# A change to a kernel

A Trainium2 kernel in Tile for eight cores. Each change is traced through the code before it is run; then its result is given, and at the end why.

## The inputs

From the reference program:

~~~python
kernel_name = 'mk_seq_preln_d1_jaxref_r8_046dd5'
~~~

The reference program's inputs, by name, type and shape, before any split over the cores:

~~~text
L0_attn_hidden_states: bfloat16 [8, 512, 256]
L0_attn_q_w: bfloat16 [2048, 256]
L0_attn_q_b: bfloat16 [2048]
L0_attn_k_w: bfloat16 [2048, 256]
L0_attn_k_b: bfloat16 [2048]
L0_attn_v_w: bfloat16 [2048, 256]
L0_attn_v_b: bfloat16 [2048]
L0_attn_a_w: bfloat16 [16, 256]
L0_attn_a_b: bfloat16 [16]
L0_attn_b_w: bfloat16 [16, 256]
L0_attn_b_b: bfloat16 [16]
L0_attn_og_w: bfloat16 [2048, 256]
L0_attn_o_w: bfloat16 [256, 2048]
L0_attn_o_b: bfloat16 [256]
L0_ffn_w_fc: bfloat16 [640, 256]
L0_ffn_w_proj: bfloat16 [256, 640]
~~~

## The kernel

This version passes the check below.

~~~python
import concourse.bass as bass
import concourse.tile as tile
from concourse import mybir
from concourse.masks import make_identity
F32 = mybir.dt.float32
BF16 = mybir.dt.bfloat16
AF = mybir.ActivationFunctionType
ALU = mybir.AluOpType
NH, D, H, L = 16, 128, 256, 512
NT = L // 128
HF = 640
NF = HF // 128
BLOCKS = [(0, 1), (2,), (3,)]
NB = len(BLOCKS)
LN_EPS = 1e-5
NORM_EPS2 = float(D) * 1e-24
def input_shard_spec():
    return {"L0_attn_hidden_states": (("core_a", "core_b", "hbm"), None, None)}
def kernel(tc, ins, outs):
    nc = tc.nc
    x_d = ins["L0_attn_hidden_states"][0]
    out_d = outs[0]
    import contextlib
    with contextlib.ExitStack() as es:
        cst = es.enter_context(tc.sbuf_pool(name="cst", bufs=1))
        wk = es.enter_context(tc.sbuf_pool(name="wk", bufs=4))
        ps = es.enter_context(tc.psum_pool(name="ps", bufs=4))
        dr = es.enter_context(tc.tile_pool(name="dr", bufs=1, space=bass.MemoryType.DRAM))
        def mm(shape, dtype=F32, name="mm"):
            return ps.tile(shape, dtype, tag="mm", name=name)
        def opb(c, shape, name="op"):
            return ps.tile(shape, F32, tag=f"op{c}", name=name, bufs=1)
        ET = mybir.EngineType
        es.enter_context(tc.manual_schedule(engines={ET.PE, ET.Activation, ET.DVE, ET.Pool, ET.SP}))
        xt = cst.tile([128, NT, H], BF16, name="xt")
        xv = x_d.rearrange("(t p) f -> p t f", p=128)
        nc.sync.dma_start(out=xt[:, 0:2, :], in_=xv[:, 0:2, :])
        nc.scalar.dma_start(out=xt[:, 2:4, :], in_=xv[:, 2:4, :])
        qkb_row = cst.tile([32, D], BF16, name="qkb_row")
        nc.scalar.dma_start(out=qkb_row[0:16, :], in_=ins["L0_attn_q_b"][:].rearrange("(h d) -> h d", d=D))
        nc.scalar.dma_start(out=qkb_row[16:32, :], in_=ins["L0_attn_k_b"][:].rearrange("(h d) -> h d", d=D))
        wT = {}
        for nm in ("q", "k", "v", "og"):
            wT[nm] = cst.tile([128, 2, NH * D], BF16, name=f"w{nm}T")
        bwT = cst.tile([128, 2, NH], BF16, name="bwT")
        owT = cst.tile([128, NH, H], BF16, name="owT")
        fcT = cst.tile([128, 2, HF], BF16, name="fcT")
        pjT = cst.tile([128, NF, H], BF16, name="pjT")
        vb = cst.tile([128, NH * D], BF16, name="vb")
        ob = cst.tile([128, H], BF16, name="ob")
        bb = cst.tile([128, NH], BF16, name="bb")
        def wload(nm, g):
            sl = slice(g * 512, (g + 1) * 512)
            nc.sync.dma_start_transpose(out=wT[nm][:, :, sl], in_=ins[f"L0_attn_{nm}_w"][sl, :])
        def wrest(nm):
            dst, src = {"ow": (owT, "L0_attn_o_w"), "fc": (fcT, "L0_ffn_w_fc"), "pj": (pjT, "L0_ffn_w_proj"),
                        "bw": (bwT, "L0_attn_b_w")}[nm]
            nc.sync.dma_start_transpose(out=dst[:], in_=ins[src][:, :])
        wload("q", 0)
        wload("k", 0)
        wrest("bw")
        nc.sync.dma_start(out=bb[:], in_=ins["L0_attn_b_b"][:].partition_broadcast(128))
        for g in range(1, 4):
            wload("q", g)
            wload("k", g)
        wload("v", 0)
        wload("og", 0)
        nc.sync.dma_start(out=vb[:], in_=ins["L0_attn_v_b"][:].partition_broadcast(128))
        nc.sync.dma_start(out=ob[:], in_=ins["L0_attn_o_b"][:].partition_broadcast(128))
        wrest("fc")
        wrest("pj")
        wrest("ow")
        late = [lambda: (wload("og", 1), wload("v", 1)), lambda: (wload("og", 2), wload("v", 2)),
                lambda: (wload("og", 3), wload("v", 3)), lambda: None]
        wz = cst.tile([128, 512], BF16, name="wz")
        nc.vector.memset(wz[:], 0.0)
        eps_t = cst.tile([128, 1], F32, name="eps_t")
        nc.vector.memset(eps_t[:], LN_EPS)
        ones_c = cst.tile([128, 1], BF16, name="ones_c")
        nc.vector.memset(ones_c[:], 1.0)
        ones_f = cst.tile([128, 128], F32, name="ones_f")
        nc.gpsimd.memset(ones_f[:], 1.0)
        ptz = [cst.tile([128, 8, 128], BF16, name=f"pt{i}") for i in range(2)]
        for one in ptz:
            nc.gpsimd.memset(one[:], 0.0)
        dummy = cst.tile([128, 1], F32, name="dummy")
        nc.scalar.activation(dummy[:], eps_t[:], AF.Sqrt)
        ident = cst.tile([128, 128], BF16, name="ident")
        make_identity(nc, ident[:])
        mask = cst.tile([128, 64], BF16, name="mask")
        nc.gpsimd.memset(mask[:], 1.0)
        for c in range(2):
            half = mask[c * 64:(c + 1) * 64, :]
            nc.gpsimd.affine_select(out=half, in_=half, compare_op=ALU.is_ge, fill=0.0, base=0,
                                    pattern=[[1, 64]], channel_multiplier=-1)
        def warm(n, cols=512):
            wps = mm([128, 512], name="warm")
            for _ in range(n):
                nc.tensor.matmul(wps[:, 0:cols], lhsT=wz[:, 0:128], rhs=wz[:, 0:cols], start=True, stop=True)
        warm(10)
        I32 = mybir.dt.int32
        def rsqrt_steps(eng, w, y, n, nm):
            ti = wk.tile([128, n], I32, name=f"nt{nm}", bufs=2)
            a = wk.tile([128, n], F32, name=f"na{nm}", bufs=2)
            eng.tensor_scalar(ti[:], w.bitcast(I32), 1, None, ALU.arith_shift_right)
            yield
            eng.tensor_scalar(y.bitcast(I32), ti[:], -1.0, 1597463007.0, ALU.mult, ALU.add)
            yield
            for _ in range(2):
                eng.tensor_tensor(a[:], y, y, ALU.mult)
                yield
                eng.scalar_tensor_tensor(a[:], a[:], -0.5, w, ALU.mult, ALU.mult)
                yield
                eng.scalar_tensor_tensor(y, a[:], 1.5, y, ALU.add, ALU.mult)
                yield
        def normalize(eng, dst, src, mean, rs):
            if eng == "act":
                nb = wk.tile([128, 1], F32, name="nb")
                nc.vector.scalar_tensor_tensor(nb[:], mean, -1.0, rs, ALU.mult, ALU.mult)
                nc.scalar.activation(dst, src, AF.Identity, scale=rs, bias=nb[:])
            else:
                eng.tensor_scalar(dst, src, mean, rs, ALU.subtract, ALU.mult)
        hsT = cst.tile([128, 2, L], BF16, name="hsT")
        mv1 = cst.tile([128, NT, 2], F32, name="mv1")
        rs1 = cst.tile([128, NT], F32, name="rs1")
        st1 = wk.tile([128, NT, 6], F32, name="st1", bufs=1)
        def stats(*ts):
            for t in ts:
                nc.vector.bn_stats(out=st1[:, t, :], in_=xt[:, t, :])
        def aggr(*ts):
            for t in ts:
                nc.vector.bn_aggr(out=mv1[:, t, :], in_=st1[:, t, :])
        def std(half):
            hl = slice(2 * half, 2 * half + 2)
            nc.scalar.activation(rs1[:, hl], mv1[:, hl, 1], AF.Sqrt, bias=eps_t[:])
        def rstd(half):
            hl = slice(2 * half, 2 * half + 2)
            nc.vector.reciprocal(rs1[:, hl], rs1[:, hl])
        def norm_T(t, copy):
            hs = wk.tile([128, H], BF16, name="hs1")
            normalize(nc.vector, hs[:], xt[:, t, :], mv1[:, t, 0:1], rs1[:, t:t + 1])
            tp = mm([128, 2, 128], BF16, name="tp1")
            for kb in range(2):
                nc.tensor.transpose(tp[:, kb, :], hs[:, kb * 128:(kb + 1) * 128], ident[:])
            copy(hsT[:, :, t * 128:(t + 1) * 128], tp[:])
        bps = opb(0, [128, 512], name="bps")[:].bitcast(BF16)[:, 0:32]
        nc.tensor.transpose(bps, qkb_row[:], ident[0:32, 0:32])
        qkb = cst.tile([128, 32], F32, name="qkb")
        stats(0, 1)
        aggr(0, 1)
        std(0)
        stats(2, 3)
        rstd(0)
        aggr(2, 3)
        std(1)
        norm_T(0, nc.scalar.copy)
        warm(1, 256)
        norm_T(1, nc.scalar.copy)
        rstd(1)
        warm(1, 256)
        norm_T(2, nc.scalar.copy)
        norm_T(3, nc.vector.tensor_copy)
        nc.vector.tensor_copy(qkb[:], bps)
        side = []
        pace = [1]
        def pull(n):
            for _ in range(n * pace[0]):
                ready = [one for one in side if not one[1]]
                for one in side:
                    one[1] = max(one[1] - 1, 0)
                for one in sorted(ready, key=lambda one: (one[2], one[3] == turn[0])):
                    try:
                        one[1] = next(one[0]) or 0
                        turn[0] += 1
                        one[3] = turn[0]
                        break
                    except StopIteration:
                        side.remove(one)
        turn = [1]
        def add(gen, rank=1):
            side.append([gen, 0, rank, 0])
        qT = cst.tile([128, NH, L], BF16, name="qT")
        kT = cst.tile([128, NH, L], BF16, name="kT")
        ssq = {}
        rn = cst.tile([128, 4, 2, 4, NT], F32, name="rn")
        rqd = dr.tile([64, 128], BF16, name="rqd")
        rqbc = cst.tile([128, NH, L], BF16, name="rqbc")
        sqs = {}
        K_ON_DVE = (0, 1, 2, 3, 5, 8, 11, 14)
        Q_SQ_DVE = (4, 7, 9, 12, 15)
        def qk_proj(h):
            for j, (nm, dst) in enumerate(zip("qk", (qT, kT))):
                p = (opb(j, [128, L], name="qk") if h % 3 == 2 else mm([128, L], name="qk"))[:]
                for kb in range(2):
                    nc.tensor.matmul(p, lhsT=wT[nm][:, kb, h * D:(h + 1) * D], rhs=hsT[:, kb, :],
                                     start=kb == 0, stop=kb == 1)
                bias = qkb[:, j * 16 + h:j * 16 + h + 1]
                if j == 1 and h in K_ON_DVE:
                    nc.vector.tensor_scalar(dst[:, h, :], p, bias, None, ALU.add)
                    pull(1)
                else:
                    nc.scalar.activation(dst[:, h, :], p, AF.Identity, bias=bias)
        def qk_sq(h):
            for j in (1, 0):
                dst = (qT, kT)[j]
                sq = wk.tile([128, L], BF16, name=f"sq{j}")
                eng = nc.gpsimd if j == 0 and h not in Q_SQ_DVE else nc.vector
                eng.tensor_tensor(sq[:], dst[:, h, :], dst[:, h, :], ALU.mult)
                if eng is nc.vector:
                    pull(1)
                sqs[h, j] = sq
        def qk_sums(h):
            if h % 4 == 0:
                ssq[h // 4] = ps.tile([128, 2, 4, NT], F32, name="ssq", tag="y", bufs=2)
            for j in (1, 0):
                sq = sqs.pop((h, j))
                for t in range(NT):
                    nc.tensor.matmul(ssq[h // 4][:, j, h % 4, t:t + 1], lhsT=sq[:, t * 128:(t + 1) * 128],
                                     rhs=ones_c[:], start=True, stop=True)
        bz = cst.tile([128, NT, NH], F32, name="bz")
        beta = cst.tile([128, NH, NT], F32, name="beta")
        rkb = cst.tile([128, NH, NT], F32, name="rkb")
        def norm_begin(g):
            w = wk.tile([128, 32], F32, name="nw", bufs=2)
            nc.vector.tensor_scalar(w[:], ssq[g][:].rearrange("p a h t -> p (a h t)"), NORM_EPS2, None,
                                    ALU.max)
            return w
        def norm_steps(g, w):
            y = rn[:, g, :, :, :].rearrange("p a h t -> p (a h t)")
            yield from rsqrt_steps(nc.vector, w[:], y, 32, "n")
            rqb = wk.tile([128, 16], BF16, name="rqb", bufs=2)
            nc.vector.tensor_copy(rqb[:], rn[:, g, 0, :, :].rearrange("p h t -> p (h t)"))
            nc.vector.tensor_tensor(rkb[:, g * 4:(g + 1) * 4, :], rn[:, g, 1, :, :],
                                    beta[:, g * 4:(g + 1) * 4, :], ALU.mult)
            yield 4
            rqp = mm([16, 128], BF16, name="rqp")
            nc.tensor.transpose(rqp[:], rqb[:], ident[:])
            yield 2
            rqs = wk.tile([16, 128], BF16, name="rqs", bufs=2)
            nc.vector.tensor_copy(rqs[:], rqp[:])
            nc.sync.dma_start(out=rqd[g * 16:(g + 1) * 16, :], in_=rqs[:])
            src = rqd[g * 16:(g + 1) * 16, :].rearrange("a b -> (a b)")
            nc.sync.dma_start(out=rqbc[:, g * 4:(g + 1) * 4, :].rearrange("p h l -> p (h l)"),
                              in_=src.partition_broadcast(128))
            late.pop(0)()
            yield
        def beta_logits():
            bp = mm([128, NT, NH], name="bp")
            for t in range(NT):
                for kb in range(2):
                    nc.tensor.matmul(bp[:, t, :], lhsT=hsT[:, kb, t * 128:(t + 1) * 128], rhs=bwT[:, kb, :],
                                     start=kb == 0, stop=kb == 1)
            nc.vector.tensor_tensor(bz[:], bp[:], bb[:].unsqueeze(1).to_broadcast([128, NT, NH]), ALU.add)
        def betas():
            nc.scalar.activation(beta[:].rearrange("p h t -> p t h"), bz[:], AF.Softplus)
        tern = {}
        fsc = cst.tile([128, 1], F32, name="fsc")
        def tern_steps(w, nm):
            wf = w[:].rearrange("p a b -> p (a b)")
            n = wf.shape[1]
            C = n // 5
            lo = cst.tile([128, n], BF16, name=f"lo{nm}")
            I16 = mybir.dt.int16
            nc.vector.tensor_scalar(lo[:].bitcast(I16), wf.bitcast(I16), 0x7FFF, None, ALU.bitwise_and)
            yield 3
            p = mm([128, 1], name=f"abp{nm}")
            for c in range(n // 128):
                nc.tensor.matmul(p[:], lhsT=lo[:, c * 128:(c + 1) * 128], rhs=ones_c[:], start=c == 0,
                                 stop=c == n // 128 - 1)
            yield 1
            s = cst.tile([128, 1], F32, name=f"abs{nm}")
            nc.vector.tensor_copy(s[:], p[:])
            yield 3
            p = mm([128, 1], name=f"abt{nm}")
            nc.tensor.matmul(p[:], lhsT=ones_f[:], rhs=s[:], start=True, stop=True)
            yield 1
            m = cst.tile([128, 1], F32, name=f"mean{nm}")
            nc.vector.tensor_scalar(m[:], p[:], 1.0 / (n * 128), 1e-5, ALU.mult, ALU.max)
            yield
            th = cst.tile([128, 2], F32, name=f"th{nm}")
            nc.vector.tensor_scalar(th[:, 0:1], m[:], 0.7, None, ALU.mult)
            nc.vector.tensor_scalar(th[:, 1:2], m[:], -0.7, None, ALU.mult)
            yield
            nc.vector.tensor_scalar(lo[:], wf, th[:, 1:2], None, ALU.is_lt)
            yield
            nc.vector.tensor_scalar(wf, wf, th[:, 0:1], None, ALU.is_gt)
            yield
            for c in range(5):
                cs = slice(c * C, (c + 1) * C)
                nc.gpsimd.tensor_tensor(wf[:, cs], wf[:, cs], lo[:, cs], ALU.subtract)
                yield
            tern[nm] = m
        def tern_all():
            yield from tern_steps(fcT, "fc")
            yield from tern_steps(pjT, "pj")
            nc.vector.tensor_tensor(fsc[:], tern["fc"][:], tern["fc"][:], ALU.mult)
            nc.vector.tensor_tensor(fsc[:], fsc[:], tern["pj"][:], ALU.mult)
            yield
        x1 = cst.tile([128, NT, H], F32, name="x1")
        fin = cst.tile([128, NT, H], BF16, name="fin")
        hs2T = cst.tile([128, 2, L], BF16, name="hs2T")
        items = []
        for b, tl in enumerate(BLOCKS):
            n = 8 // len(tl)
            items += [(b, list(range(h, h + n)), tl) for h in range(0, NH, n)]
        nj = len(items)
        vs, scs, pts, grs, ops, gos, ys = {}, {}, {}, {}, {}, {}, {}
        def v_piece(J, i):
            b, hl, tl = items[J]
            t = tl[i % len(tl)]
            h0 = hl[0] if len(tl) == 2 else hl[4 * i]
            p = opb(i, [128, 512], name="v")
            for kb in range(2):
                nc.tensor.matmul(p[:], lhsT=hsT[:, kb, t * 128:(t + 1) * 128],
                                 rhs=wT["v"][:, kb, h0 * D:h0 * D + 512], start=kb == 0, stop=kb == 1)
            v = wk.tile([128, 512], BF16, name="v_sb", bufs=4)
            nc.vector.tensor_tensor(v[:], p[:], vb[:, h0 * D:h0 * D + 512], ALU.add)
            for hh in range(4):
                vs[J, h0 + hh, t] = v[:, hh * D:(hh + 1) * D]
        def pairs(J):
            b, hl, tl = items[J]
            return [(h, t) for h in hl for t in tl]
        def stage_s(J):
            sp = mm([128, 8, 64], name="S")
            for n, (h, t) in enumerate(pairs(J)):
                for c in range(2):
                    tk = slice(t * 128 + c * 64, t * 128 + c * 64 + 64)
                    nc.tensor.matmul(sp[c * 64:(c + 1) * 64, n, :], lhsT=kT[:, h, tk], rhs=qT[:, h, tk],
                                     start=True, stop=True, skip_group_check=True)
            scs[J] = sp, wk.tile([128, 8, 64], BF16, name="sc", bufs=2)
        def stage_sc(J, pr):
            sp, sc = scs[J]
            for n, (h, t) in list(enumerate(pairs(J)))[pr * 4:pr * 4 + 4]:
                nc.scalar.activation(sc[:, n, :], sp[:, n, :], AF.Copy, scale=rkb[:, h, t:t + 1])
        def stage_pt(J):
            sc = scs.pop(J)[1]
            for c in range(2):
                cs = slice(c * 64, (c + 1) * 64)
                eng = nc.vector
                eng.tensor_tensor(ptz[J % 2][cs, :, cs], sc[cs, :, :],
                                  mask[cs, :].unsqueeze(1).to_broadcast([64, 8, 64]), ALU.mult)
                pull(1)
        def stage_pv(J):
            op = [opb(c, [128, 4, 128]) for c in range(2)]
            for n, (h, t) in enumerate(pairs(J)):
                nc.tensor.matmul(op[n // 4][:, n % 4, :], lhsT=vs[J, h, t], rhs=ptz[J % 2][:, n, :], start=True,
                                 stop=True)
            ops[J] = op
        def stage_og(J, pr):
            b, hl, tl = items[J]
            hl = hl[pr * len(hl) // 2:(pr + 1) * len(hl) // 2]
            tok = slice(tl[0] * 128, (tl[-1] + 1) * 128)
            N = len(tl) * 128
            p = mm([128, len(hl), N], name="og")
            for n, h in enumerate(hl):
                for kb in range(2):
                    nc.tensor.matmul(p[:, n, :], lhsT=wT["og"][:, kb, h * D:(h + 1) * D], rhs=hsT[:, kb, tok],
                                     start=kb == 0, stop=kb == 1)
            gs = wk.tile([128, len(hl), N], BF16, name=f"gs{len(tl)}", bufs=3)
            nc.scalar.activation(gs[:], p[:], AF.Silu)
            if pr == 0:
                grs[J] = wk.tile([128, 8, 128], BF16, name="gr", bufs=3)
            gr = grs[J][:, pr * 4:pr * 4 + 4, :].rearrange("p n i -> p (n i)")
            nc.gpsimd.tensor_tensor(gr.rearrange("p (h l) -> p h l", l=N), gs[:], rqbc[:, hl[0]:hl[-1] + 1, tok],
                                    ALU.mult)
        def stage_go(J, half):
            if half == 0:
                gos[J] = wk.tile([128, 8, 128], BF16, name="go", bufs=2)
            sl = slice(half * 4, half * 4 + 4)
            nc.vector.tensor_tensor(gos[J][:, sl, :], ops[J][half][:], grs[J][:, sl, :], ALU.mult)
        def stage_y(J, half):
            b, hl, tl = items[J]
            go = gos[J]
            if b not in ys:
                ys[b] = ps.tile([128, len(tl), H], F32, name="y", tag="y", bufs=2)
                for i, t in enumerate(tl):
                    nc.tensor.matmul(ys[b][:, i, :], lhsT=ident[:], rhs=xt[:, t, :], start=i == 0, stop=False,
                                     skip_group_check=True)
                    nc.tensor.matmul(ys[b][:, i, :], lhsT=ident[:], rhs=ob[:], start=False, stop=False,
                                     skip_group_check=True)
            for n, (h, t) in list(enumerate(pairs(J)))[half * 4:half * 4 + 4]:
                nc.tensor.matmul(ys[b][:, tl.index(t), :], lhsT=go[:, n, :],
                                 rhs=owT[:, h, :], start=False, stop=h == NH - 1, skip_group_check=True)
        every = [cst.tile([128, nt, 8, H], BF16, name=f"every{b}")
                 for b, nt in enumerate(map(len, BLOCKS))]
        def send(b, i):
            t = BLOCKS[b][i]
            cc.remote_dma_broadcast_einops(every[b][:, i, :, :], fin[:, t, :], remote_sem=cc.sems[t],
                                           repeat="R p f -> S p R f")
            cc.wait_inc(cc.sems[t], 16, acquire=[every[b][:, i, :, :]])
            nc.sync.dma_start(out=out_d[:, t * 128:(t + 1) * 128, :].rearrange("r p f -> p r f"),
                              in_=every[b][:, i, :, :])
        def ffn_steps(b, last):
            t0 = BLOCKS[b][0]
            tiles = range(len(BLOCKS[b]))
            nt = len(tiles)
            N = nt * 128
            c0 = (t0 + tiles[0]) * 128
            mv = wk.tile([128, nt, 2], F32, name="mv2", bufs=2)
            rs = wk.tile([128, nt], F32, name="rs2", bufs=2)
            for n, i in enumerate(tiles):
                st = wk.tile([128, 6], F32, name="st2", bufs=2)
                nc.vector.bn_stats(out=st[:], in_=ys[b][:, i, :])
                yield
                nc.vector.bn_aggr(out=mv[:, n, :], in_=st[:])
                if last:
                    nc.scalar.activation(rs[:, n:n + 1], mv[:, n, 1:2], AF.Sqrt, bias=eps_t[:])
            yield
            if last:
                nc.vector.reciprocal(rs[:], rs[:])
                yield
            else:
                w = wk.tile([128, nt], F32, name="lw", bufs=2)
                nc.vector.tensor_scalar(w[:], mv[:, :, 1], LN_EPS, None, ALU.add)
                yield
                yield from rsqrt_steps(nc.vector, w[:], rs[:], nt, "l")
                yield 1
            hss = []
            for n, i in enumerate(tiles):
                hs = wk.tile([128, H], BF16, name="hs2")
                normalize(nc.vector if last else "act", hs[:], ys[b][:, i, :], mv[:, n, 0:1], rs[:, n:n + 1])
                hss.append(hs)
                yield
            if last:
                warm(3)
            else:
                yield 6
            for n, i in enumerate(tiles):
                t = t0 + i
                tp = mm([128, 2, 128], BF16, name="tp2")
                for kb in range(2):
                    nc.tensor.transpose(tp[:, kb, :], hss[n][:, kb * 128:(kb + 1) * 128], ident[:])
                if last:
                    nc.scalar.copy(hs2T[:, :, t * 128:(t + 1) * 128], tp[:])
                else:
                    yield 1
                    nc.vector.tensor_copy(hs2T[:, :, t * 128:(t + 1) * 128], tp[:])
                nc.scalar.copy(x1[:, t, :], ys[b][:, i, :])
                yield
            if not last:
                yield 2
            f = wk.tile([128, NF, N], BF16, name="f", bufs=2)
            for c in range(NF):
                fp = mm([128, N], name="fc")
                for kb in range(2):
                    nc.tensor.matmul(fp[:], lhsT=fcT[:, kb, c * 128:(c + 1) * 128],
                                     rhs=hs2T[:, kb, c0:c0 + N], start=kb == 0, stop=kb == 1)
                r = wk.tile([128, N], BF16, name="r")
                nc.scalar.activation(r[:], fp[:], AF.Relu)
                if not last:
                    yield 2
                nc.vector.tensor_tensor(f[:, c, :], r[:], r[:], ALU.mult)
                yield
            if not last:
                yield 2
            for n, i in enumerate(tiles):
                t = t0 + i
                pp = mm([128, H], name="pj")
                for c in range(NF):
                    nc.tensor.matmul(pp[:], lhsT=f[:, c, n * 128:(n + 1) * 128], rhs=pjT[:, c, :],
                                     start=c == 0, stop=c == NF - 1)
                yield 0 if last else 2
                nc.vector.scalar_tensor_tensor(fin[:, t, :], pp[:], fsc[:], x1[:, t, :], ALU.mult, ALU.add)
                send(b, i)
                yield
        for h in range(NH + 2):
            if h < NH:
                qk_proj(h)
            if 1 <= h <= NH:
                qk_sq(h - 1)
            if h >= 2:
                qk_sums(h - 2)
                if (h - 2) % 4 == 3:
                    add(norm_steps((h - 2) // 4, norm_begin((h - 2) // 4)), 0)
            if h == 2:
                beta_logits()
            if h == 4:
                betas()
            if h == 8:
                nc.scalar.activation(dummy[:], eps_t[:], AF.Silu)
                add(tern_all())
            if h == NH - 4:
                v_piece(0, 0)
            if h == NH - 3:
                v_piece(0, 1)
            if h == NH - 2:
                stage_og(0, 0)
            if h == NH - 1:
                stage_s(0)
                stage_sc(0, 0)
                stage_sc(0, 1)
                stage_og(0, 1)
            if h == NH:
                stage_pt(0)
                stage_og(1, 0)
            pull(2)
        stage_og(1, 1)
        for J in range(nj):
            b = items[J][0]
            more = J + 1 < nj
            ahead = J + 2 < nj
            if more:
                stage_s(J + 1)
                stage_sc(J + 1, 0)
            stage_pv(J)
            stage_go(J, 0)
            pull(2)
            stage_go(J, 1)
            pull(1)
            if ahead:
                stage_og(J + 2, 0)
            if more:
                stage_sc(J + 1, 1)
            if ahead:
                stage_og(J + 2, 1)
                pull(1)
            if more:
                v_piece(J + 1, 0)
                pull(2)
                stage_pt(J + 1)
                pull(1)
                stage_y(J, 0)
                pull(2)
                v_piece(J + 1, 1)
                pull(2)
                stage_y(J, 1)
            else:
                nc.scalar.activation(dummy[:], eps_t[:], AF.Sqrt)
                stage_y(J, 0)
                stage_y(J, 1)
                warm(2)
            pull(3)
            if items[J][1][-1] == NH - 1 and more:
                if b == 0:
                    assert not late
                    cc = es.enter_context(tc.collective(replica_groups=[list(range(8))],
                                                        shared_outs=[e[:] for e in every], sems=NT))
                add(ffn_steps(b, False), b)
                pace[0] = 2
        add(ffn_steps(NB - 1, True), NB)
        pull(10000)
~~~

## The check

Each version is built for the chip and then run in the instruction-level simulator with its race detector on. The run must end, and the outputs must be finite and agree with the reference within bounds. A version can fail by a data race, a semaphore race, a deadlock, NaN or inf, wrong values, a read of memory that it has not written, or a refusal by the build. The simulator fills memory that was never written with NaN and refuses most reads of bytes that still belong to an earlier tile. Tile gives a tile its slot at its first write; tiles of one tag take their slots in the order in which the code first writes them, while other ready work may be reordered; a deadlock over slots is found when the kernel is built.

## Change 1, to the kernel above

~~~diff
--- before.py
+++ after.py
@@ -76,6 +76,8 @@
         nc.vector.memset(wz[:], 0.0)
         eps_t = cst.tile([128, 1], F32, name="eps_t")
         nc.vector.memset(eps_t[:], LN_EPS)
+        mhalf = cst.tile([128, 2], F32, name="mhalf")
+        nc.gpsimd.memset(mhalf[:], -0.5)
         ones_c = cst.tile([128, 1], BF16, name="ones_c")
         nc.vector.memset(ones_c[:], 1.0)
         ones_f = cst.tile([128, 128], F32, name="ones_f")
@@ -113,6 +115,11 @@
                 yield
                 eng.scalar_tensor_tensor(y, a[:], 1.5, y, ALU.add, ALU.mult)
                 yield
+        def rsqrt_pool(dst, src, eps):
+            n = src.shape[-1]
+            w = wk.tile([128, n], F32, name=f"rw{n}")
+            nc.gpsimd.tensor_scalar(w[:], src, eps, None, ALU.add)
+            nc.gpsimd.tensor_tensor(dst, w[:], mhalf[:, 0:n], ALU.pow)
         def normalize(eng, dst, src, mean, rs):
             if eng == "act":
                 nb = wk.tile([128, 1], F32, name="nb")
@@ -390,79 +397,76 @@
             cc.wait_inc(cc.sems[t], 16, acquire=[every[b][:, i, :, :]])
             nc.sync.dma_start(out=out_d[:, t * 128:(t + 1) * 128, :].rearrange("r p f -> p r f"),
                               in_=every[b][:, i, :, :])
-        def ffn_steps(b, last):
-            t0 = BLOCKS[b][0]
-            tiles = range(len(BLOCKS[b]))
-            nt = len(tiles)
-            N = nt * 128
-            c0 = (t0 + tiles[0]) * 128
+        ff = {}
+        def ffn_ln(b, last=False):
+            nt = len(BLOCKS[b])
             mv = wk.tile([128, nt, 2], F32, name="mv2", bufs=2)
             rs = wk.tile([128, nt], F32, name="rs2", bufs=2)
-            for n, i in enumerate(tiles):
+            for i in range(nt):
                 st = wk.tile([128, 6], F32, name="st2", bufs=2)
                 nc.vector.bn_stats(out=st[:], in_=ys[b][:, i, :])
-                yield
-                nc.vector.bn_aggr(out=mv[:, n, :], in_=st[:])
-                if last:
-                    nc.scalar.activation(rs[:, n:n + 1], mv[:, n, 1:2], AF.Sqrt, bias=eps_t[:])
-            yield
+                nc.vector.bn_aggr(out=mv[:, i, :], in_=st[:])
             if last:
+                nc.scalar.activation(rs[:], mv[:, :, 1], AF.Sqrt, bias=eps_t[:])
                 nc.vector.reciprocal(rs[:], rs[:])
-                yield
             else:
-                w = wk.tile([128, nt], F32, name="lw", bufs=2)
-                nc.vector.tensor_scalar(w[:], mv[:, :, 1], LN_EPS, None, ALU.add)
-                yield
-                yield from rsqrt_steps(nc.vector, w[:], rs[:], nt, "l")
-                yield 1
-            hss = []
-            for n, i in enumerate(tiles):
-                hs = wk.tile([128, H], BF16, name="hs2")
-                normalize(nc.vector if last else "act", hs[:], ys[b][:, i, :], mv[:, n, 0:1], rs[:, n:n + 1])
-                hss.append(hs)
-                yield
-            if last:
-                warm(3)
-            else:
-                yield 6
-            for n, i in enumerate(tiles):
-                t = t0 + i
-                tp = mm([128, 2, 128], BF16, name="tp2")
-                for kb in range(2):
-                    nc.tensor.transpose(tp[:, kb, :], hss[n][:, kb * 128:(kb + 1) * 128], ident[:])
-                if last:
-                    nc.scalar.copy(hs2T[:, :, t * 128:(t + 1) * 128], tp[:])
-                else:
-                    yield 1
-                    nc.vector.tensor_copy(hs2T[:, :, t * 128:(t + 1) * 128], tp[:])
-                nc.scalar.copy(x1[:, t, :], ys[b][:, i, :])
-                yield
-            if not last:
-                yield 2
-            f = wk.tile([128, NF, N], BF16, name="f", bufs=2)
-            for c in range(NF):
+                rsqrt_pool(rs[:], mv[:, :, 1], LN_EPS)
+            N = nt * 128
+            ff[b] = dict(mv=mv, rs=rs, hs={}, tp={}, f=wk.tile([128, NF, N], BF16, name=f"f{nt}", bufs=1))
+        def ffn_hs(b, i, eng):
+            hs = wk.tile([128, H], BF16, name="hs2")
+            normalize(eng, hs[:], ys[b][:, i, :], ff[b]["mv"][:, i, 0:1], ff[b]["rs"][:, i:i + 1])
+            ff[b]["hs"][i] = hs
+        def ffn_tp(b, i):
+            tp = mm([128, 2, 128], BF16, name="tp2")
+            for kb in range(2):
+                nc.tensor.transpose(tp[:, kb, :], ff[b]["hs"][i][:, kb * 128:(kb + 1) * 128], ident[:])
+            ff[b]["tp"][i] = tp
+        def ffn_tc(b, i, copy):
+            t = BLOCKS[b][i]
+            copy(hs2T[:, :, t * 128:(t + 1) * 128], ff[b]["tp"][i][:])
+        def ffn_x1(b, i):
+            nc.scalar.copy(x1[:, BLOCKS[b][i], :], ys[b][:, i, :])
+        def ffn_fc(b, *cs):
+            N = len(BLOCKS[b]) * 128
+            c0 = BLOCKS[b][0] * 128
+            for c in cs:
                 fp = mm([128, N], name="fc")
                 for kb in range(2):
                     nc.tensor.matmul(fp[:], lhsT=fcT[:, kb, c * 128:(c + 1) * 128],
                                      rhs=hs2T[:, kb, c0:c0 + N], start=kb == 0, stop=kb == 1)
-                r = wk.tile([128, N], BF16, name="r")
+                r = wk.tile([128, N], BF16, name=f"r{N}")
                 nc.scalar.activation(r[:], fp[:], AF.Relu)
-                if not last:
-                    yield 2
-                nc.vector.tensor_tensor(f[:, c, :], r[:], r[:], ALU.mult)
-                yield
-            if not last:
-                yield 2
-            for n, i in enumerate(tiles):
-                t = t0 + i
-                pp = mm([128, H], name="pj")
-                for c in range(NF):
-                    nc.tensor.matmul(pp[:], lhsT=f[:, c, n * 128:(n + 1) * 128], rhs=pjT[:, c, :],
-                                     start=c == 0, stop=c == NF - 1)
-                yield 0 if last else 2
-                nc.vector.scalar_tensor_tensor(fin[:, t, :], pp[:], fsc[:], x1[:, t, :], ALU.mult, ALU.add)
-                send(b, i)
-                yield
+                nc.vector.tensor_tensor(ff[b]["f"][:, c, :], r[:], r[:], ALU.mult)
+        def ffn_pj(b, i):
+            t = BLOCKS[b][i]
+            pp = mm([128, H], name="pj")
+            for c in range(NF):
+                nc.tensor.matmul(pp[:], lhsT=ff[b]["f"][:, c, i * 128:(i + 1) * 128], rhs=pjT[:, c, :],
+                                 start=c == 0, stop=c == NF - 1)
+            nc.vector.scalar_tensor_tensor(fin[:, t, :], pp[:], fsc[:], x1[:, t, :], ALU.mult, ALU.add)
+            send(b, i)
+        DV, AC = nc.vector.tensor_copy, nc.scalar.copy
+        plan = {
+            (4, 0): lambda: ffn_ln(0),
+            (4, 2): lambda: ffn_hs(0, 0, nc.vector),
+            (4, 3): lambda: ffn_hs(0, 1, "act"),
+            (4, 5): lambda: (ffn_tp(0, 0), ffn_tp(0, 1), ffn_tc(0, 0, DV), ffn_tc(0, 1, DV)),
+            (4, 6): lambda: (ffn_x1(0, 0), ffn_x1(0, 1)),
+            (4, 7): lambda: ffn_fc(0, 0),
+            (5, 1): lambda: ffn_fc(0, 1),
+            (5, 2): lambda: ffn_fc(0, 2),
+            (5, 3): lambda: ffn_fc(0, 3),
+            (5, 4): lambda: ffn_fc(0, 4),
+            (5, 6): lambda: ffn_pj(0, 0),
+            (5, 7): lambda: ffn_pj(0, 1),
+            (6, 0): lambda: ffn_ln(1),
+            (6, 4): lambda: ffn_hs(1, 0, "act"),
+            (6, 5): lambda: (ffn_tp(1, 0), ffn_tc(1, 0, DV), ffn_x1(1, 0)),
+            (6, 6): lambda: ffn_fc(1, 0, 1),
+            (6, 7): lambda: ffn_fc(1, 2, 3, 4),
+            (7, 1): lambda: ffn_pj(1, 0),
+        }
         for h in range(NH + 2):
             if h < NH:
                 qk_proj(h)
@@ -499,43 +503,50 @@
             b = items[J][0]
             more = J + 1 < nj
             ahead = J + 2 < nj
+            def slot(k, n):
+                plan.get((J, k), lambda: None)()
+                pull(n)
             if more:
                 stage_s(J + 1)
                 stage_sc(J + 1, 0)
+            slot(0, 0)
             stage_pv(J)
             stage_go(J, 0)
-            pull(2)
             stage_go(J, 1)
-            pull(1)
+            slot(1, 3)
             if ahead:
                 stage_og(J + 2, 0)
             if more:
                 stage_sc(J + 1, 1)
+            slot(2, 0)
             if ahead:
                 stage_og(J + 2, 1)
-                pull(1)
+            slot(3, 1)
             if more:
                 v_piece(J + 1, 0)
-                pull(2)
+                slot(4, 2)
                 stage_pt(J + 1)
-                pull(1)
+                slot(5, 1)
                 stage_y(J, 0)
-                pull(2)
+                slot(6, 2)
                 v_piece(J + 1, 1)
                 pull(2)
-                stage_y(J, 1)
             else:
                 nc.scalar.activation(dummy[:], eps_t[:], AF.Sqrt)
                 stage_y(J, 0)
-                stage_y(J, 1)
-                warm(2)
-            pull(3)
-            if items[J][1][-1] == NH - 1 and more:
-                if b == 0:
-                    assert not late
-                    cc = es.enter_context(tc.collective(replica_groups=[list(range(8))],
-                                                        shared_outs=[e[:] for e in every], sems=NT))
-                add(ffn_steps(b, False), b)
-                pace[0] = 2
-        add(ffn_steps(NB - 1, True), NB)
-        pull(10000)
+            stage_y(J, 1)
+            slot(7, 3)
+            if J == 3:
+                pull(1000)
+                assert not late and not side
+                cc = es.enter_context(tc.collective(replica_groups=[list(range(8))],
+                                                    shared_outs=[e[:] for e in every], sems=NT))
+        b = NB - 1
+        ffn_ln(b, True)
+        warm(3)
+        ffn_hs(b, 0, nc.vector)
+        ffn_tp(b, 0)
+        ffn_tc(b, 0, AC)
+        ffn_fc(b, *range(NF))
+        ffn_x1(b, 0)
+        ffn_pj(b, 0)
~~~

### Trace

1. The diff, hunk by hunk.
 - Constants: new `mhalf` in `cst`, F32 [128, 2], filled with -0.5 on gpsimd.
 - `rsqrt_pool`: new `wk` tiles `rw1`/`rw2`; two gpsimd instructions, an add and a `pow`.
 - `ffn_steps` becomes `ffn_ln`, `ffn_hs`, `ffn_tp`, `ffn_tc`, `ffn_x1`, `ffn_fc`, `ffn_pj`, with state in `ff`. `f` becomes `f2`/`f1` with bufs=1; `r` becomes `r256`/`r128`; tags `lw`, `ntl`, `nal` go. `plan` maps (J, k) to pieces.
 - Main loop: `slot(k, n)` runs a piece, then pulls; `stage_go(J, 1)` moves ahead of the pulls; the collective opens at `J == 3` after `pull(1000)`; the last FFN is written straight out.

2. `mhalf` and `rsqrt_pool`. `nc.gpsimd.memset(mhalf[:], -0.5)` writes both columns at the start; `mhalf[:, 0:n]` has n = 2 or 1, so it stays inside. The source is `mv[:, :, 1]`, [128, nt], in SBUF, so Pool touches no PSUM. `w`, `mhalf` and `rs` are F32 of shape [128, n] starting at partition 0. Each Q7 core works on its own 16 partitions, so the pow reads only partitions that the same core wrote in the add, and Tile tracks that dependency too. Is `pow` allowed in a gpsimd `tensor_tensor`? The Trainium skill does not say. No printed line contradicts it, so a small build risk stays. As arithmetic, (var + 1e-5)^-0.5 has a positive base and is finite; it is what the two Newton steps approximated.

3. Item numbering. `BLOCKS[0]` has two tiles, n = 4, heads 0, 4, 8, 12: J = 0..3. Block 1 has n = 8: J = 4, 5. Block 2: J = 6, 7. nj = 8. `plan` keys use J = 4..7. Slots 4, 5 and 6 exist only when `more`, that is J ≤ 6; the only key with J = 7 is (7, 1), and `slot(1, 3)` is unconditional. Every key is therefore reached once.

4. Is each `ys` complete when read? `ffn_ln(0)` runs at (4, 0), after `stage_y(3, 1)` issued the last head group of block 0. `ffn_ln(1)` runs at (6, 0), after `stage_y(5, 1)`. `ffn_ln(2)` runs after the loop, past `stage_y(7, 1)`. All are reads after the last accumulation in code order, and Tile turns them into waits.

5. Slots of PSUM tag `y`, bufs=2. Order of first writes: ssq0, ssq1, ssq2, ssq3, ys0, ys1, ys2. ys0 takes ssq2's slot and ys1 takes ssq3's, whose reader `norm_begin(3)` ran at h = 17. ys1 is first written in `stage_y(4, 0)`, between (4, 5) and (4, 6); ys0 is still read by `ffn_x1(0, ·)` at (4, 6). Does that conflict? No: ys1 sits in the other bank. ys2 is first written in `stage_y(6, 0)`, and needs ys0's slot, whose last read was at (4, 6). It is not held back.

6. Slots of tag `mm`, bufs=4. The longest-lived tile is S, from `stage_s(J + 1)` to `stage_sc(J + 1, 1)`. At J = 5, between the two lie the `fc` of (5, 1) and the og tile, each read by its consumer at once: at most three tiles out of four. At J = 6 there is no og (J + 2 = 8). At (4, 5) two `tp2` tiles are written before either is copied; S and og have been consumed by then. `ffn_fc(1, 2, 3, 4)` takes three tiles, each read by its Relu before the next is written. At J = 7, (7, 1) takes one `pj`. No tile's release stands behind a first write that needs its slot.

7. `op0`/`op1`, bufs=1: `stage_pv(J)` writes both, `stage_go(J, 0)` and `stage_go(J, 1)` read both, and only then does `v_piece(J + 1, ·)` write. Moving `stage_go(J, 1)` earlier only shortens the hold.

8. SBUF slots. `f1`, bufs=1, serves blocks 1 and 2: block 2's `f` is allocated in `ffn_ln(2)`, but first written in the last `ffn_fc`, after `ffn_pj(1, 0)` at (7, 1) read block 1's. `f2` is used once. `mv2`/`rs2`, bufs=2: block 2 takes block 0's slots, last read at (4, 3). `hs2` has four tiles for four slots. Space: `f` goes from 2 × 2560 = 5120 B to 2560 + 1280 = 3840 B; `r` adds 4 × 256 = 1024 B; `mhalf` and the `rw` tiles are small. Growth is negligible.

9. Do the side generators still run ahead of their readers? Through J = 3 `pace` is 1, in the old code as well. Old pulls per J before `stage_og(J + 2, 0)`: 2 + 1 = 3; new: 0 + 3. Before `v_piece`: 1 in both. Then 2, two inside `stage_pt`, 1, 2, 2, 3 in both. So `rqbc` and the `late` weight loads are issued at the same points as before for J ≤ 3. From J = 4 on everything has been drained.

10. Does `assert not late and not side` hold? Each pull iteration lowers every countdown and steps at most one generator. `tern_all` needs two passes of about twenty yields with countdowns up to 3; a norm generator needs around a dozen. 1000 iterations outlast them, and `side.remove(one)` empties the list. `late` has four entries, popped once by each of four norm generators. The assert closes. It also means `fcT`, `pjT` and `fsc` are final before (4, 7) and (5, 6), and the removed final `pull(10000)` has nothing left to run.

11. The collective. `send` uses `cc`, bound at the end of J = 3; the first `ffn_pj` is at (5, 6). Sends go t = 0, 1, 2, 3, each with its own `cc.sems[t]` and one `wait_inc(…, 16)`, as in the old sequence, identical on all cores. `send` itself is not altered: local send first, then the wait. Could the wait block an engine on which another core's send depends? Send t on each core needs only earlier instructions and earlier sends, so induction over t lets all finish. The Pool pow of (6, 0) lies behind sends 0 and 1 at worst, which changes nothing in that argument. No transposing DMA is issued after `late` is empty, so none is newly issued beside the remote writes.

12. Data flow in the pieces. Block 0: `ffn_hs(0, 0)` on vector with one PSUM input and [128, 1] scalars; `ffn_hs(0, 1)` through `nb` and Identity. `ffn_tp` reads `hs` written at (4, 2) and (4, 3). `ffn_tc` writes `hs2T` columns 0:256, and `ffn_fc(0, ·)` reads c0 = 0, N = 256. Block 1 uses 256:384, block 2 uses 384:512. All five c are issued before each pj: (4, 7) to (5, 4), (6, 6) and (6, 7), and `range(NF)`. `ffn_x1` precedes `ffn_pj` for every block: (4, 6), (6, 5), and the last lines. DVE and ACT both read the ys0 bank; Tile serializes same-bank pairs, so no collision.

13. The last block: `ffn_ln(b, True)` has nt = 1, Sqrt with `eps_t`, then the reciprocal: the same formula as before. `warm(3)` writes a tile nobody reads, as other calls do.

14. No failure was found. The riskiest new access is Pool's `pow` into `rs`, read by DVE at (4, 2); it closes on `mhalf` and `mv` being written earlier and on Tile's dependency, leaving only the legality of the operation open. The next riskiest is ys2 over ys0, closed by `ffn_x1(0, ·)` at (4, 6). The forecast is a pass, with a refused `pow` as the main alternative.

Verdict before the run: it passes the check (chance of passing: 82 in 100).

### Result

The version passed the check.

## Why change 1 passed

A near version read memory that it had not written, or went out of bounds:

~~~text
concourse.bass_interp.WorkerFailure: Worker process crashed during simulation: 1 (exit code 1), 2 (exit code 1), 3 (exit code 1), 4 (exit code 1), 5 (exit code 1), 6 (exit code 1), 7 (exit code 1), 8 (exit code 1)
Worker 1 raised RuntimeError: Attempt to read data for sbuf tensor rqbc_229 (id: 41) accessed memory that's uninitialized
(The other workers' errors are in this exception's `raised`, and on stderr.)
~~~

From that version to this one:

~~~diff
--- before.py
+++ after.py
@@ -514,5 +514,5 @@
             stage_go(J, 0)
             stage_go(J, 1)
-            slot(1, 2)
+            slot(1, 3)
             if ahead:
                 stage_og(J + 2, 0)
@@ -531,10 +531,10 @@
                 slot(6, 2)
                 v_piece(J + 1, 1)
-                pull(1)
+                pull(2)
             else:
                 nc.scalar.activation(dummy[:], eps_t[:], AF.Sqrt)
                 stage_y(J, 0)
             stage_y(J, 1)
-            slot(7, 2)
+            slot(7, 3)
             if J == 3:
                 pull(1000)
~~~

The place where the near version broke is the read of `rqbc[:, hl[0]:hl[-1] + 1, tok]` in `stage_og`. Only `norm_steps` writes `rqbc`, and it advances at most one step per pull, waiting out each count that it yields. The rule comes from the check, where a version can fail by a read of memory that it has not written: here `rqbc` must be written in code order before `stage_og` reads it.

Alone, a generator issues the `rqbc` DMA on its 17th pull: eight `rsqrt_steps` yields, then `yield 4` and `yield 2`. Each group from 1 on loses one more pull to its predecessor's last step, so group 3, added at h = 17, writes on its 18th. Its first reader is `stage_og(3, 0)`, at J = 1 after `slot(1, ...)`.

- This version: 2 pulls at h = 17, 16 in J = 0 (3+1+2+2+1+2+2+3), 3 in J = 1. That is 21; the write falls on the last pull of J = 0, `slot(7, 3)`.
- Near version: 2 + 13 (2+1+2+2+1+2+1+2) + 2 = 17, one short. Heads 12 and 13 are read before the DMA is issued.

The message names `rqbc` as uninitialized, which fits; it names no heads, so group 3 comes from the count. Group 2 is safe in both versions: its write is the first pull of `slot(1, ...)` at J = 0, just before `stage_og(2, 0)`.

The trace in hindsight. Right. Step 9 decided it: its pull totals match the old code, 16 per J, so the writes keep their places. It closed by equality with the old kernel and never counted the 18 pulls that group 3 needs.

Step 10 is false in "two passes of about twenty yields": `tern_steps` yields 13 times per pass, 27 in `tern_all` with its last. The conclusion stands.

Step 14 ranked `pow` and `ys2` as riskiest and missed `rqbc`. The pass settles step 2's doubt about the build accepting `pow` on gpsimd, and step 10's assert. It settles nothing about the chip.

To carry over. Where a generator stepped by `pull` writes a tile that straight-line code reads, and a change moves or resizes the pulls, count the pulls up to the writing step, contention included, against those issued before the first read.
